# Attention value products on TensorE issued in two column halves around the second score matmul and the row-maximum matmul

A Trainium2 kernel in raw Bass, reviewed for correctness before it was run.

## The reference

~~~python
import numpy as np
import jax
import jax.numpy as jnp
def _softmax(x, axis=-1):
    return jax.nn.softmax(x, axis=axis)
def _gelu(x):
    return jax.nn.gelu(x, approximate=True)
def _silu(x):
    return jax.nn.silu(x)
def _sigmoid(x):
    return jax.nn.sigmoid(x)
def _layernorm(x, axis=-1, eps=1e-05):
    m = jnp.mean(x, axis=axis, keepdims=True)
    v = jnp.var(x, axis=axis, keepdims=True)
    return (x - m) / jnp.sqrt(v + eps)
def _scatter_add(tgt, idx, src, axis=0):
    return tgt.at[idx].add(src)
def _segment_sum(src, seg, n):
    return jax.ops.segment_sum(src, seg, n)
kernel_name = 'mk_macaron_d1_jaxref_r4_e17090'
def setup_inputs(seed: int=0):
    np.random.seed(seed)
    _w = jnp.asarray
    def _L0_attn_setup():
        import jax, jax.numpy as jnp
        import numpy as np
        H = 16
        def _alibi_slopes(n):
            start = 2.0 ** (-2.0 ** (-(np.log2(n) - 3)))
            return np.array([start * start ** i for i in range(n)], dtype=np.float32)
        key = jax.random.key(seed)
        ks = jax.random.split(key, 6)
        B, L, C = (2, 512, 256)
        scale = 0.02
        return {'q': jax.random.normal(ks[0], (B, L, C), dtype=jnp.float32), 'Wq': jax.random.normal(ks[1], (C, C), dtype=jnp.float32) * scale, 'Wk': jax.random.normal(ks[2], (C, C), dtype=jnp.float32) * scale, 'Wv': jax.random.normal(ks[3], (C, C), dtype=jnp.float32) * scale, 'Wo': jax.random.normal(ks[4], (C, C), dtype=jnp.float32) * scale, 'bo': jax.random.normal(ks[5], (C,), dtype=jnp.float32) * scale}
    _L0_attn_in = _L0_attn_setup()
    def _L0_ffn_setup():
        import jax, jax.numpy as jnp
        import numpy as np
        DIM = 256
        HIDDEN = 768
        SCALE = 1.0 / 127.0
        def _dequant(w_int, dtype):
            return w_int.astype(dtype) * jnp.asarray(SCALE, dtype)
        key = jax.random.key(seed)
        k_x, k_g, k_u, k_d = jax.random.split(key, 4)
        x = jax.random.normal(k_x, (4, 512, DIM), dtype=jnp.float32)
        w_gate = jax.random.randint(k_g, (HIDDEN, DIM), -127, 128, dtype=jnp.int32)
        w_up = jax.random.randint(k_u, (HIDDEN, DIM), -127, 128, dtype=jnp.int32)
        w_down = jax.random.randint(k_d, (DIM, HIDDEN), -127, 128, dtype=jnp.int32)
        return {'x': x, 'w_gate': w_gate, 'w_up': w_up, 'w_down': w_down}
    _L0_ffn_in = _L0_ffn_setup()
    _d = {'L0_attn_q': _L0_attn_in['q'], 'L0_attn_Wq': _L0_attn_in['Wq'], 'L0_attn_Wk': _L0_attn_in['Wk'], 'L0_attn_Wv': _L0_attn_in['Wv'], 'L0_attn_Wo': _L0_attn_in['Wo'], 'L0_attn_bo': _L0_attn_in['bo'], 'L0_ffn_w_gate': _L0_ffn_in['w_gate'], 'L0_ffn_w_up': _L0_ffn_in['w_up'], 'L0_ffn_w_down': _L0_ffn_in['w_down']}
    _x0 = _d['L0_attn_q']
    _d['L0_attn_q'] = jax.random.normal(jax.random.fold_in(jax.random.key(seed), 1), (8, 512, 256), dtype=_x0.dtype)
    del _x0
    return _d
def reference(L0_attn_q, L0_attn_Wq, L0_attn_Wk, L0_attn_Wv, L0_attn_Wo, L0_attn_bo, L0_ffn_w_gate, L0_ffn_w_up, L0_ffn_w_down):
    def _L0_attn_ref(q, Wq, Wk, Wv, Wo, bo):
        import jax, jax.numpy as jnp
        import numpy as np
        H = 16
        def _alibi_slopes(n):
            start = 2.0 ** (-2.0 ** (-(np.log2(n) - 3)))
            return np.array([start * start ** i for i in range(n)], dtype=np.float32)
        B, L, C = q.shape
        D = C // H
        inv_sqrt_d = jnp.asarray(D, q.dtype) ** (-0.5)
        def proj(x, W):
            return (x @ W.T).reshape(B, L, H, D).transpose(0, 2, 1, 3)
        qh, kh, vh = (proj(q, Wq), proj(q, Wk), proj(q, Wv))
        pos = jnp.arange(L)
        rel = jnp.abs(pos[None, :] - pos[:, None]).astype(q.dtype)
        slopes = jnp.asarray(_alibi_slopes(H), dtype=q.dtype)
        bias = (-slopes)[:, None, None] * rel
        scores = jnp.einsum('bhld,bhsd->bhls', qh, kh) * inv_sqrt_d + bias[None]
        attn = jax.nn.softmax(scores, axis=-1)
        out = jnp.einsum('bhls,bhsd->bhld', attn, vh)
        out = out.transpose(0, 2, 1, 3).reshape(B, L, C)
        return out @ Wo.T + bo
    def _L0_ffn_ref(x, w_gate, w_up, w_down):
        import jax, jax.numpy as jnp
        import numpy as np
        DIM = 256
        HIDDEN = 768
        SCALE = 1.0 / 127.0
        def _dequant(w_int, dtype):
            return w_int.astype(dtype) * jnp.asarray(SCALE, dtype)
        wg = _dequant(w_gate, x.dtype)
        wu = _dequant(w_up, x.dtype)
        wd = _dequant(w_down, x.dtype)
        gate = jnp.einsum('bsd,hd->bsh', x, wg)
        up = jnp.einsum('bsd,hd->bsh', x, wu)
        h = jax.nn.silu(gate) * up
        return jnp.einsum('bsh,dh->bsd', h, wd)
    x = L0_attn_q
    x = x + 0.5 * _L0_ffn_ref(_layernorm(x, axis=-1), L0_ffn_w_gate, L0_ffn_w_up, L0_ffn_w_down)
    x = x + _L0_attn_ref(_layernorm(x, axis=-1), L0_attn_Wq, L0_attn_Wk, L0_attn_Wv, L0_attn_Wo, L0_attn_bo)
    x = x + 0.5 * _L0_ffn_ref(_layernorm(x, axis=-1), L0_ffn_w_gate, L0_ffn_w_up, L0_ffn_w_down)
    return x
_drawn_inputs = setup_inputs
def setup_inputs(seed=0):
    import zlib
    import numpy as np
    out = dict(_drawn_inputs(seed))
    spreads = {}
    factors = {'L0_attn_Wq': 35.652,
     'L0_attn_Wk': 35.332,
     'L0_attn_Wv': 34.73,
     'L0_attn_Wo': 34.803,
     'L0_attn_bo': 64.0}
    for name, (base, spread) in spreads.items():
        noise = np.random.default_rng([zlib.crc32(name.encode()), seed]).standard_normal(out[name].shape)
        drawn = base * np.exp(spread * noise) if base else spread * noise
        out[name] = jnp.asarray(drawn.astype(out[name].dtype))
    for name, factor in factors.items():
        out[name] = (out[name] * factor).astype(out[name].dtype)
    return out
~~~

## The kernel before

This version passed the check below.

Parts that the change does not touch are left out, as marked.

~~~python
from contextlib import ExitStack
import numpy as np
import concourse.bass as bass
from concourse import mybir
F32 = mybir.dt.float32
F32R = mybir.dt.float32r
I32 = mybir.dt.int32
ALU = mybir.AluOpType
ACT = mybir.ActivationFunctionType
P = 128
B, L, C = 8, 512, 256
H, D = 16, 16
FF = 768
TT = L // P
KC = C // P
FT = FF // P
QH = 4
NQ = H // QH
STEPS = 2 * TT
NSEG = 6
HALVES = (0, 43, 85)
TERMS = 3
ROW_BIAS = TERMS * D
ROW_MAX = ROW_BIAS + 2 * NSEG
ROWS = ROW_MAX + 2
GROUP = 64
NP = H // 2
CHUNKS = 2
MOVES = 16 * 2 * TERMS
DEQ = float(np.float32(1.0 / 127.0))
EXACT = 4096.0
EPS = 1e-5
MAGIC = float(0x5F3759DF)
NEWTON = 3
LINKS = 3 + 3 * NEWTON
LN_OPS = TT + TT + LINKS
# ... lines 37 to 39 left out
def head_of(n, j, i):
    return QH * n + j + 2 * i
HEADS_IN_ORDER = [head_of(n, j, i) for n in range(NQ) for j in range(2) for i in range(2)]
SLOPE_UNITS = [float(slopes()[0]), 1.0]
def tables():
# ... lines 45 to 53 left out
    qb = np.zeros((2, 2 * NSEG, NP, L), np.float32)
    for n in range(NQ):
        for j in range(2):
            for i in range(2):
# ... lines 58 to 62 left out
    for e in range(2):
        at = e * P + np.arange(P)
        far = np.abs(at - centre[half[at] // 2])
        over = (half[at][None, :] == half[at][:, None]) & (far[None, :] > far[:, None])
        excess = np.where(over, 2.0 * np.abs(at[None, :] - at[:, None]), 0.0)
        by_head = -slopes().astype(np.float64)[HEADS_IN_ORDER]
        diag[:, e] = np.exp(by_head[None, :, None] * excess[:, None, :])
    scale = np.array([D ** -0.5 / np.float32(SLOPE_UNITS[p % 2]) for p in range(P)], np.float32).reshape(P, 1)
    return {"q_bias": qb, "k_bias": kb, "diag_table": diag, "eye_table": np.eye(P, dtype=np.float32), "q_scale": scale}
FILLS = {
    (0, 1): "xt0_next", (0, 3): "xt1_next", (0, 4): "max1", (0, 5): "heads3_prev", (0, 7): "qk0_next",
    (1, 1): "turn0_prev", (1, 3): "qk1_next", (1, 4): "max2", (1, 5): "heads0", (1, 7): "qk2_next",
    (2, 1): "turn1_prev", (2, 3): "v0_next", (2, 4): "max3", (2, 5): "heads1", (2, 7): "qk3_next",
    (3, 1): "v1_next", (3, 3): "out0_prev", (3, 4): "max0_next", (3, 5): "heads2", (3, 7): "out1_prev",
}
ALL_FILLS = list(FILLS.values())
BANKS_BEFORE = {"qk0_next": 4, "qk1_next": 5, "v0_next": 4, "v1_next": 5, "qk2_next": 4, "qk3_next": 5, "max0_next": 4}
FILLS_BEFORE = list(BANKS_BEFORE)
FIRST_ROWS_AT = {2: range(0, 2), 3: range(2, TT)}
FIRST_TURN_AT = (4, 1)
FIRST_AT = {(4, 4): "qk0_next", (4, 5): "qk1_next", (5, 0): "v0_next", (5, 1): "v1_next", (5, 2): "qk2_next", (5, 3): "qk3_next"}
FIRST_MAX_AT = {(B - 3, 5): range(0, 2), (B - 2, 0): range(2, 4), (B - 2, 2): range(4, 6), (B - 2, 4): range(6, 8),
                (B - 2, 5): range(8, 10), **{(B - 1, f): range(2 * f + 10, 2 * f + 12) for f in range(FT)}}
FIRST_MAX_DOWN = {2: range(22, 24), 4: range(24, 26)}
FIRST_V = 5
LAST_BLOCKS_AT = {(2, 3): 0, (2, 6): 1, (3, 1): 2, (3, 3): 3}
APPLY_AT = {(1, 2): 0, (1, 4): 1, (1, 6): 2, (2, 2): 3}
FIRST_ROWS_C_AT = {(1, 3): 0, (1, 6): 1, (2, 3): 2, (3, 1): 3}
PLACE_AT = {(3, 4): 0, (3, 5): 1, (3, 6): 2}
DIVIDE_LATER, SPLIT_LATER = 2, 2
FIRST_FILLS = [f for f in ALL_FILLS if not f.endswith("_prev")]
LAST_FILLS = [f for f in ALL_FILLS if not f.endswith("_next") or f.startswith("xt")]
TAIL_FILLS = ["heads3_prev", "turn0_prev", "turn1_prev", "out0_prev", "out1_prev"]
TAIL_AT = {(0, 1): "heads3_prev", (1, 1): "turn0_prev", (1, 4): "turn1_prev", (2, 1): "out0_prev", (2, 4): "out1_prev"}
IN_ORDER = ([(-1, f) for f in FILLS_BEFORE] + [(0, f) for f in FIRST_FILLS] +
            [(b, f) for b in range(1, B - 1) for f in ALL_FILLS] +
            [(B - 1, f) for f in LAST_FILLS] + [(B, f) for f in TAIL_FILLS])
MAX_TILES = 2 * NQ * STEPS
MAX_LEAD = 26
def max_tiles_at(b, step):
    made = MAX_LEAD + 2 * step
    return range(made, min(made + 2, MAX_TILES) if b == B - 1 else made + 2)
SPLIT_POOL, SPLIT_DVE, HEADS, OUT = ("qk", "turn"), ("xt",), ("heads",), ("out",)
SPLIT = SPLIT_POOL + SPLIT_DVE
STAGED = SPLIT + HEADS + OUT
def count_before(b, name, kinds):
    return len([f for _, f in IN_ORDER[:IN_ORDER.index((b, name))] if f.startswith(kinds)])
def fill_no(b, name):
    return count_before(b, name, ("",))
def slot_of(b, name):
    return count_before(b, name, STAGED) % 2
def two_before(b, name):
    staged = [(c, f) for c, f in IN_ORDER if f.startswith(STAGED)]
    i = staged.index((b, name))
    return staged[i - 2] if i >= 2 else None
def build_program(nc, d_x, d_wgu, d_wdn, d_watt, d_bo, d_qb, d_kb, d_diag, d_eye, d_scale, d_out):
    d_qrows = nc.dram_tensor("q_rows_scratch", (2, 2 * NSEG, NP, L), F32).ap()
    d_krows = nc.dram_tensor("k_rows_scratch", (ROWS - ROW_BIAS, L), F32).ap()
    with ExitStack() as ctx:
        def sem(name):
            return ctx.enter_context(nc.semaphore(name))
        cursor = [-(-nc.sbuf_base // 32) * 32]
        def sb(name, shape, dt=F32, at=None):
            size = 4 * int(np.prod(shape[1:]))
            offset = cursor[0] if at is None else at
            if at is None:
                cursor[0] += -(-size // 32) * 32
            assert offset + size <= nc.sbuf_usable_end
            return nc.alloc_sbuf_tensor_at(name, shape, dt, offset=offset)
        def here():
            return cursor[0]
        x_sb = sb("x_sb", [P, B * TT * C])
        wgu_r = sb("wgu_r", [P, KC, 2 * FF], F32R, at=here())
        wgu = sb("wgu", [P, KC, 2 * FF])
        wdn_r = sb("wdn_r", [P, FT, C], F32R, at=here())
        wdn = sb("wdn", [P, FT, C])
        wqkv = sb("wqkv", [P, 2, KC, 3 * C], F32R)
        wo = sb("wo", [P, 2, KC, C], F32R)
        bo = sb("bo", [P, C])
        eye = sb("eye", [P, P])
        diag = sb("diag", [P, 2, H, P])
        q_scale = sb("q_scale", [P, 1])
        q_aug = [sb(f"q_aug{side}", [P, NP, L], F32R) for side in range(2)]
        wgu_i = sb("wgu_i", [P, KC, 2 * FF], I32, at=here())
        wdn_i = sb("wdn_i", [P, FT, C], I32, at=here() + 4 * KC * 2 * FF)
        k_aug0 = sb("k_aug0", [P, NP, L], F32R)
        v_aug = sb("v_aug", [P, TT, H, 2 * D])
        xn = sb("xn", [P, TT, C])
        xnt = sb("xnt", [P, 2, KC, L], F32R)
        row_max = sb("row_max", [P, 2, 2, 2, TT])
        max_in = sb("max_in", [P, 2, 2, 2, TT])
        den = sb("den", [P, 2, TT, QH, 1])
        stats = sb("stats", [P, 2, TT, 6])
        mean_var = sb("mean_var", [P, 2, TT, 2])
# ... lines 157 to 170 left out
        cursor[0] = own
        probs = sb("probs", [P, 2, QH, L])
        k_aug = [k_aug0, sb("k_aug1", [P, NP, L], F32R)]
        v_new = sb("v_new", [P, TT, C])
        max_row = sb("max_row", [2 * TT * QH, P], F32R)
        cursor[0] = max(here(), ffn_end)
        parts = sb("parts", [P, 2, 2, L], F32R)
        heads_t = sb("heads_t", [P, L])
        heads = sb("heads", [P, TT, C])
        att_t = sb("att_t", [P, 2, KC, L], F32R)
        stage = sb("stage", [P, 2, L])
        ps = ctx.enter_context(nc.psum_tensor("ps", [P, 8, L], F32))
        scores_at, max_at, pv, misc = 0, 4, ps[:, 6, :], 7
        gate_at, up_at, turn_at, y_at = 0, 2, 4, 6
        def first(b):
# ... lines 186 to 188 left out
        def bank_of(b, name):
            return ps[:, BANKS_BEFORE[name] if b < 0 else misc, :]
        x_in = [sem(f"x_loaded{b}") for b in range(B)]
        gu_in = [sem(f"gu_in{k}") for k in range(KC)]
# ... lines 193 to 214 left out
        st_done, exp_done, fixed = sem("st_done"), sem("exp_done"), sem("fixed")
        pv_done, heads_t_ready, den_ready, v_ready = (sem(n) for n in ("pv_done", "heads_t_ready", "den_ready", "v_ready"))
        block = ctx.enter_context(nc.Block())
        def wait(eng, s, value):
# ... lines 219 to 225 left out
        def fills_of(b):
            return FIRST_FILLS if first(b) else LAST_FILLS if last(b) else ALL_FILLS
        def x_of(b, tile, n=1):
            at = b * (TT * C) + tile * C
            return x_sb[:, bass.ds(at, n * C)]
        def fill_parts(b, name):
            base = name.split("_")[0]
            seq = b + 1 if name.endswith("_next") else b - 1 if name.endswith("_prev") else b
            return seq, base[:-1], int(base[-1])
        def hi_and_lo(name):
            base = name.split("_")[0]
            kind, part = base[:-1], int(base[-1])
            if kind == "qk":
                return parts[:, part % 2, 0, :], parts[:, part % 2, 1, :]
            to = xnt if kind == "xt" else att_t
            return to[:, 0, part, :], to[:, 1, part, :]
        @block.sync
        def _(sp):
# ... lines 244 to 267 left out
            def move_rows(b, name):
# ... lines 269 to 272 left out
                for i in range(2):
                    for term, half in enumerate((0, 0, 1) if is_k else (0, 1, 0)):
                        at = i * GROUP + term * D
                        to = (k_aug if is_k else q_aug)[seq % 2][at:at + D, pairs, :].bitcast(F32)
                        sp.dma_start(to.rearrange("p q t -> p (q t)"),
                                     parts[i * GROUP:(i + 1) * GROUP, is_k, half, :].bitcast(F32)
# ... lines 279 to 293 left out
            for b in range(B):
                move_max(b, "max1")
                if not last(b):
                    wait(sp, st_done, b * (NQ * STEPS))
                    move_rows(b, "qk0_next")
                move_max(b, "max2")
# ... lines 300 to 313 left out
        def _(pool):
            pool.wait_ge(w_seen, KC + 2)
            nc.gpsimd.partition_all_reduce(w_top[:, :], w_max[:, KC + 1:KC + 2], P, bass.bass_isa.ReduceOp.max).then_inc(w_reduced, 1)
            def lay_ones():
                pool.wait_ge(w_ready, KC + 1)
                nc.gpsimd.memset(v_aug[:], 1.0).then_inc(ones_set, 1)
                pool.wait_ge(ones_set, 1)
            def split_hidden(w, b):
# ... lines 322 to 334 left out
                if w == 0 and b == FIRST_V:
                    pool.wait_ge(drained, fill_no(-1, "v1_next") + 1)
                    for quad in range(3):
                        place_v(0, quad)
            def place_v(b, quad):
                nc.gpsimd.tensor_copy(
                    v_aug[:, :, quad * QH:(quad + 1) * QH, 0:D],
                    v_new[:, :, quad * QH * D:(quad + 1) * QH * D].rearrange("p t (g d) -> p t g d", g=QH),
                ).then_inc(v_ready, 1)
            def split(b, name):
# ... lines 345 to 360 left out
            pool.wait_ge(att_in, 16 * 2)
            def add_bo(b, tiles):
                if first(b):
                    pool.wait_ge(first_rows_ready, TT)
# ... lines 365 to 368 left out
            add_bo(0, range(TT))
            def turn(b):
                for n in range(NQ):
                    for s in range(STEPS):
                        kt, pair = s // 2, s % 2
                        g = b * (NQ * STEPS) + n * STEPS + s
                        if (n, s) == (0, 3) and not first(b):
                            pool.wait_ge(pv_done, b * (NQ * TT))
                        if (n, s) in PLACE_AT and not last(b):
                            pool.wait_ge(pv_done, b * (NQ * TT) + (PLACE_AT[n, s] + 1) * TT)
                            pool.wait_ge(drained, fill_no(b, "v1_next") + 1)
                        pool.wait_ge(exp_done, g + 1)
# ... lines 381 to 396 left out
        def _(act):
# ... lines 398 to 435 left out
            def empty(b, name):
# ... lines 437 to 449 left out
                elif kind == "v":
                    if not (isinstance(seq, int) and seq == 0):
                        act.wait_ge(v_ready, NQ * seq)
                    nc.scalar.copy(v_new[:, 2 * part:2 * part + 2, :],
                                   bank.rearrange("p (t c) -> p t c", t=2)).then_inc(drained, 1)
                elif kind == "max":
                    quad_no = seq * NQ + part
                    wait(act, max_moved, quad_no * (16 * 2))
                    nc.scalar.copy(max_row[:, :], bank[0:2 * TT * QH, 0:P]).then_inc(drained, 1)
            def round_hi(b, name):
                seq, kind, part = fill_parts(b, name)
# ... lines 461 to 473 left out
            drain(-1, "max0_next")
            def take_heads(quad_no):
                act.wait_ge(pv_done, (quad_no + 1) * TT)
                nc.scalar.copy(heads_t[:, :], pv).then_inc(heads_t_ready, 1)
            def turn(b):
                for n in range(NQ):
                    for s in range(STEPS):
# ... lines 481 to 488 left out
                        act.wait_ge(st_done, g + 1)
                        wait(act, pv_done, quad_no * TT + kt - 1)
                        at = scores_at + 2 * pair
                        nc.scalar.activation(probs[:, kt % 2, 2 * pair:2 * pair + 2, :], ps[:, at:at + 2, :],
# ... lines 493 to 503 left out
        def _(dve):
# ... lines 505 to 512 left out
            def ln_links(at, slots, which):
                these = slice(slots[0], slots[-1] + 1)
                v, y, t = var[:, these, :], rstd[:, these, :], newton[:, these, :]
                for link in which:
# ... lines 517 to 527 left out
                    else:
                        ins = nc.vector.scalar_tensor_tensor(y, t, 1.5, y, ALU.add, ALU.mult)
                    ins.then_inc(ln_step, 1)
            def ln_apply(at, b, tiles):
                for tile in tiles:
                    dve.wait_ge(ln_step, at + LINKS)
                    nc.vector.tensor_scalar(xn[:, tile, :], x_of(b, tile), mean_var[:, 0, tile, 0:1],
                                            rstd[:, 0, tile:tile + 1], ALU.subtract, ALU.mult).then_inc(xn_ready, 1)
            def keep(at, b, slot):
                for to, of in ((kept_mean, mean_var[:, slot, :, 0]), (kept_rstd, rstd[:, slot, :])):
                    dve.wait_ge(ln_step, at + LINKS)
                    nc.vector.tensor_scalar(to[:, bass.ds(b * TT, TT)], of, 1.0, None, ALU.mult).then_inc(kept, 1)
            def apply_kept(b, tiles):
                for tile in tiles:
                    dve.wait_ge(kept, 2 * (b + 1))
                    at = b * TT + tile
                    nc.vector.tensor_scalar(xn[:, tile, :], x_of(b, tile), kept_mean[:, bass.ds(at, 1)],
                                            kept_rstd[:, bass.ds(at, 1)], ALU.subtract, ALU.mult).then_inc(xn_ready, 1)
            def first_rows_kept(tiles):
                for tile in tiles:
                    dve.wait_ge(kept, 2)
# ... lines 549 to 628 left out
            def split_weights():
# ... lines 630 to 632 left out
                nc.vector.tensor_tensor(wo[:, 1, :, :], w_att[:, :, 3 * C:4 * C], wo[:, 0, :, :].bitcast(F32),
                                        ALU.subtract).then_inc(watt_ready, 1)
            def row_maxima(b, tiles):
                for tile in tiles:
                    quad, u = tile // (2 * STEPS), tile % (2 * STEPS)
# ... lines 638 to 641 left out
                    if u == 2 * STEPS - 1:
                        negate(b * NQ + quad, quad % 2)
            def negate(quad_no, slot):
                dve.wait_ge(s1_used, (quad_no + 1) * (2 * STEPS))
                m = row_max[:, slot].rearrange("p i j t -> p i (j t)")
                hi, lo = (max_in[:, :, part].rearrange("p i j t -> p i (j t)") for part in range(2))
                nc.vector.tensor_scalar(hi.bitcast(F32R), m, -1.0, None, ALU.mult).then_inc(neg_hi, 1)
                dve.wait_ge(neg_hi, quad_no + 1)
                nc.vector.scalar_tensor_tensor(lo, m, -1.0, hi, ALU.mult, ALU.subtract).then_inc(neg_ready, 1)
            dve.wait_ge(x_in[0], 16)
            for tile in range(TT):
# ... lines 653 to 656 left out
            def largest(column, weights):
                nc.vector.tensor_reduce(w_max[:, column:column + 1], weights, mybir.AxisListType.X, ALU.max,
                                        apply_absolute_value=True).then_inc(w_seen, 1)
            dve.wait_ge(gu_in[0], 16)
            largest(0, wgu_i[:, 0, :])
# ... lines 662 to 684 left out
            def split(b, name):
                hi, lo = hi_and_lo(name)
                dve.wait_ge(split_hi, count_before(b, name, SPLIT) + 1)
                nc.vector.tensor_tensor(lo, stage[:, slot_of(b, name), :], hi.bitcast(F32), ALU.subtract
                                        ).then_inc(done[SPLIT_DVE], 1)
            def divide(b, name):
                seq, kind, part = fill_parts(b, name)
                got = stage[:, slot_of(b, name), :].rearrange("p (t g d) -> p t g d", t=TT, g=QH)
                dve.wait_ge(drained, fill_no(b, name) + 1)
                nc.vector.reciprocal(den[:, part % 2, :, :, :], got[:, :, :, D:D + 1]).then_inc(den_ready, 1)
                dve.wait_ge(den_ready, seq * NQ + part + 1)
                nc.vector.tensor_tensor(
                    heads[:, :, part * QH * D:(part + 1) * QH * D].rearrange("p t (g d) -> p t g d", g=QH),
                    got[:, :, :, 0:D], den[:, part % 2, :, :, :].to_broadcast([P, TT, QH, D]), ALU.mult
                ).then_inc(done[HEADS], 1)
            def first_rows(step):
# ... lines 701 to 709 left out
                elif step == 2:
                    ln_links(at, (0,), range(4, LINKS))
                else:
                    ln_apply(at, 0, range(TT))
            def last_blocks(step):
# ... lines 715 to 722 left out
                elif step == 2:
                    ln_links(a_done + 2 * TT, (0, 1), range(2, 7))
                else:
                    ln_links(a_done + 2 * TT, (0, 1), range(7, LINKS))
                    keep(a_done + 2 * TT, B - 2, 1)
                    keep(a_done + 2 * TT, B - 1, 0)
            def turn(b):
                for n in range(NQ):
                    for s in range(STEPS):
                        tiles = max_tiles_at(b, n * STEPS + s)
                        row_maxima(b, tiles[:1])
                        name = FILLS.get((n, s - DIVIDE_LATER))
                        if name in fills_of(b) and name.startswith(HEADS):
                            divide(b, name)
                        name = FILLS.get((n, s - SPLIT_LATER))
                        if name in fills_of(b) and name.startswith(SPLIT_DVE):
                            split(b, name)
# ... lines 740 to 743 left out
                        if b + 2 == B and (n, s) in FIRST_ROWS_C_AT:
                            first_rows(FIRST_ROWS_C_AT[n, s])
                        row_maxima(b, tiles[1:])
            turns(dve, turn)
            for tile in range(TT):
                ln_stats(0, 1, tile)
# ... lines 750 to 752 left out
        def _(pe):
            def matmul(out, lhs, rhs, start, stop, **k):
                return nc.tensor.matmul(out, lhs, rhs, start=start, stop=stop, **k)
            def turn_x(w, b):
                s = ffn[w]
                pe.wait_ge(xn_ready, TT * (2 * B + b if w == 1 else b + 1))
                if w == 1:
                    wait(pe, s["xnt_ready"], 2 * b - 2)
                else:
                    wait(pe, s["xnt_ready"], 2 * b)
                for k in range(KC):
                    for t in range(TT):
                        ins = nc.tensor.transpose(ps[:, turn_at + k, t * P:(t + 1) * P],
                                                  xn[:, t, k * P:(k + 1) * P], eye[:])
                    ins.then_inc(s["turned"], 1)
            def split_products(out, lhs, lhs_at, rhs, rhs_at, halves=range(KC)):
                for k in halves:
                    for a, c in ((0, 0), (0, 1), (1, 0)):
                        ins = matmul(out, lhs[:, a, k, lhs_at], rhs[:, c, k, rhs_at], (k, a, c) == (0, 0, 0),
                                     (k, a, c) == (KC - 1, 1, 0))
                return ins
            def fill(b, name, halves=(0, 1)):
                at = fill_no(b, name)
                seq, kind, part = fill_parts(b, name)
                tiles = [t for half in halves for t in (2 * half, 2 * half + 1)]
                bank = bank_of(b, name)
                bank_tiles = bank.rearrange("p (t c) -> p t c", t=2)
                if halves[0] == 0:
                    wait(pe, drained, at if b >= 0 or kind == "max" else at - 1)
                rows_of = xnt if b >= 0 else att_t
                if kind == "xt":
                    if halves[0] == 0:
                        pe.wait_ge(xn_ready, TT * (B + seq))
                    for t in tiles:
                        ins = nc.tensor.transpose(bank[:, t * P:(t + 1) * P], xn[:, t, part * P:(part + 1) * P], eye[:])
                elif kind == "qk":
                    if name == "qk0_next":
                        if b < 0:
                            pe.wait_ge(first_split, KC)
                            pe.wait_ge(watt_ready, 2)
                        else:
                            wait_done(pe, b, "xt1_next")
                    w0 = (part % 2) * C + (part // 2) * P
                    ins = split_products(bank, wqkv, slice(w0, w0 + P), rows_of, slice(0, L), halves)
                elif kind == "v":
                    for t in halves:
                        tok = (2 * part + t) * P
                        ins = split_products(bank_tiles[:, t, :], rows_of, slice(tok, tok + P), wqkv, slice(2 * C, 3 * C))
                elif kind == "max":
                    if halves[0] == 0:
                        pe.wait_ge(neg_ready, seq * NQ + part + 1)
                        if b < 0:
                            pe.wait_ge(s1_used, FIRST_MAX_DOWN[2][0])
                    if halves[0] == 0:
                        ins = nc.tensor.transpose(bank[0:2 * TT * QH, 0:P], max_in[:].rearrange("p i o j t -> p (i o j t)"), eye[:])
                elif kind == "heads":
                    if halves[0] == 0:
                        pe.wait_ge(heads_t_ready, seq * NQ + part + 1)
                    for t in tiles:
                        ins = nc.tensor.transpose(bank[:, t * P:(t + 1) * P], heads_t[:, t * P:(t + 1) * P], eye[:])
                elif kind == "turn":
                    if halves[0] == 0:
                        wait_done(pe, *((seq, "heads1") if part == 0 else (b, "heads3_prev")))
                    for t in tiles:
                        ins = nc.tensor.transpose(bank[:, t * P:(t + 1) * P], heads[:, t, part * P:(part + 1) * P], eye[:])
                elif kind == "out":
                    if name == "out0_prev":
                        wait_done(pe, b, "turn1_prev")
                    for t in halves:
                        tok = (2 * part + t) * P
                        ins = split_products(bank_tiles[:, t, :], att_t, slice(tok, tok + P), wo, slice(0, C))
                if halves[-1] == 1 and kind != "max":
                    ins.then_inc(filled, 1)
                if halves[0] == 0 and kind == "max":
                    ins.then_inc(filled, 1)
            def scores_for_max(b, tiles):
                for tile in tiles:
                    quad, u = (tile // (2 * STEPS)) % NQ, tile % (2 * STEPS)
                    seq = b + tile // MAX_TILES
                    pair, t, rows = 2 * quad + u // STEPS, (u % STEPS) // 2, (1 - u % 2) * GROUP
                    if u == 0 and quad == 0 and seq < 2:
                        pe.wait_ge(aug_in[seq], 16 * 4)
                    if u == 0 and quad % 2 == 0:
                        for moved in rows_moved:
                            pe.wait_ge(moved, (seq * CHUNKS + quad // 2 + 1) * MOVES)
                    if seq == 0 and tile < 2:
                        pe.wait_ge(drained, fill_no(-1, "qk3_next") + 1)
# ... lines 840 to 842 left out
                    matmul(max_bank(tile), q_aug[seq % 2][rows:rows + ROW_MAX, pair, t * P:(t + 1) * P],
                           k_aug[seq % 2][rows:rows + ROW_MAX, pair, :], True, True).then_inc(s1_done, 1)
            def ffn_turn(w, b):
                s = ffn[w]
                if w == 0:
                    pe.wait_ge(s["xnt_ready"], 2 * b + 2)
                else:
                    wait(pe, s["xnt_ready"], 2 * b)
                either(lambda weights, r: gate_up(weights[0], r, w, b))
# ... lines 852 to 861 left out
            def turn_first_rows():
                pe.wait_ge(first_rows_ready, TT)
                for k in range(KC):
                    for t in range(TT):
                        ins = nc.tensor.transpose(ps[:, turn_at + k, t * P:(t + 1) * P],
                                                  heads[:, t, k * P:(k + 1) * P], eye[:])
                    ins.then_inc(first_turned, 1)
            def gate_up(weights, dtype, w, b):
                s = ffn[w]
                for f in range(FT):
                    wait(pe, s["hid_ready"], FT * b + f - 1)
                    for which, at, done in ((0, gate_at, "gate_done"), (1, up_at, "up_done")):
                        w0 = which * FF + f * P
                        for k in range(KC):
                            for part in range(2):
                                moving = xnt[:, part, k, :]
                                ins = matmul(ps[:, at + f % 2, :], weights[:, k, w0:w0 + P],
                                             moving if dtype == F32R else moving.bitcast(F32),
                                             k == 0 and part == 0, k == KC - 1 and part == 1)
                        ins.then_inc(s[done], 1)
                    if w == 1 and (b, f) in TAIL_AT:
                        wait(pe, s["y_used"], 2 * b)
                        fill(B, TAIL_AT[b, f])
                    if w == 0 and (b, f) == FIRST_TURN_AT:
                        turn_first_rows()
                    if w == 0 and (b, f) in FIRST_AT:
                        fill(-1, FIRST_AT[b, f])
                    if w == 0 and (b, f) in FIRST_MAX_AT:
                        scores_for_max(0, FIRST_MAX_AT[b, f])
            def down(weights, dtype, w, b):
                s = ffn[w]
                for f in range(FT):
                    if f == 3 and not last(b):
                        if w == 0:
                            wait(pe, drained, len([at for at in FIRST_AT if at[0] <= b]))
                            wait(pe, s1_used, sum(len(tiles) for at, tiles in FIRST_MAX_AT.items() if at[0] <= b))
                        turn_x(w, b + 1)
                    if w == 0 and last(b):
                        if f == 0:
                            fill(-1, "max0_next")
                        if f in FIRST_MAX_DOWN:
                            scores_for_max(0, FIRST_MAX_DOWN[f])
                    for part in range(2):
                        pe.wait_ge(s["hid_lo" if part else "hid_hi"], FT * b + f + 1)
                        for t in range(TT):
                            out = ps[:, y_at + t // 2, (t % 2) * C:(t % 2 + 1) * C]
                            tokens = hid_r[:, part, f, t * P:(t + 1) * P]
                            ins = matmul(out, tokens if dtype == F32R else tokens.bitcast(F32), weights[:, f, :],
                                         f == 0 and part == 0 and t % 2 == 0, f == FT - 1 and part == 1,
                                         skip_group_check=True)
                            if f == FT - 1 and part == 1 and t % 2 == 1:
                                ins.then_inc(s["y_done"], 1)
            pe.wait_ge(eye_in, 16)
            turn_x(0, 0)
            pe.wait_ge(w_ready, KC + 1)
            pe.wait_ge(beyond_ready, 1)
            general = pe.value_load(beyond[0:1, 0:1], min_val=0, max_val=1)
            turns(pe, lambda b: ffn_turn(0, b))
            def weigh_values(quad_no, quad, kt, seq):
                pe.wait_ge(fixed, quad_no * STEPS + 2 * kt + 2)
                if kt == 0:
                    pe.wait_ge(v_ready, seq * NQ + quad + 1)
                    wait(pe, heads_t_ready, quad_no)
                for g in range(QH):
                    ins = matmul(pv[32 * g:32 * g + 32, :], v_aug[:, kt, quad * QH + g, :], probs[:, kt % 2, g, :],
                                 kt == 0, kt == TT - 1, skip_group_check=True)
                ins.then_inc(pv_done, 1)
            def scores(b, n, s, i):
                kt, pair = s // 2, s % 2
                rows = slice(i * GROUP, i * GROUP + ROWS)
                return matmul(ps[:, scores_at + 2 * pair + i, :], k_aug[b % 2][rows, 2 * n + pair, kt * P:(kt + 1) * P],
                              q_aug[b % 2][rows, 2 * n + pair, :], True, True)
            def turn(b):
                for n in range(NQ):
                    for s in range(STEPS):
                        quad_no = b * NQ + n
                        g = quad_no * STEPS + s
                        if s == 0:
                            pe.wait_ge(max_moved, (quad_no + 1) * (16 * 2))
                        wait(pe, exp_done, g - 1)
                        tiles = max_tiles_at(b, n * STEPS + s)
                        name = FILLS.get((n, s))
                        scores(b, n, s, 0)
                        if not tiles:
                            scores(b, n, s, 1).then_inc(st_done, 1)
                        scores_for_max(b, tiles[:1])
                        if s % 2 == 0:
                            if name in fills_of(b):
                                fill(b, name)
                            if s >= 4:
                                weigh_values(quad_no, n, (s - 4) // 2, b)
                            elif not (first(b) and n == 0):
                                weigh_values(quad_no - 1, (n - 1) % NQ, s // 2 + 2, b)
                        elif name in fills_of(b):
                            if first(b) and (n, s) == (0, 1):
                                pe.wait_ge(ffn[0]["y_used"], 2 * B)
                            fill(b, name)
                        if tiles:
                            scores(b, n, s, 1).then_inc(st_done, 1)
                        scores_for_max(b, tiles[1:])
            for b in range(B):
                turn(b)
            for kt in range(TT - 2, TT):
                weigh_values(B * NQ - 1, NQ - 1, kt, B - 1)
            pe.wait_ge(exp_done, B * NQ * STEPS)
            turns(pe, lambda b: ffn_turn(1, b))
def kernel(**inputs):
    import concourse.bacc as bacc
    from concourse.bass_utils import run_bass_kernel_spmd
    def laid(a):
        return np.ascontiguousarray(a)
    by_row = [head_of(2 * c + q // 2, q % 2, i) * D + d
              for c in range(CHUNKS) for i in range(2) for d in range(D) for q in range(NP // CHUNKS)]
    by_head = [h * D + d for h in HEADS_IN_ORDER for d in range(D)]
    x = np.asarray(inputs["L0_attn_q"])
    arrays = {
        "x_in": laid(x.reshape(B, TT, P, C).transpose(0, 2, 1, 3)).reshape(B, P, TT * C),
        "w_gate_up": laid(np.concatenate([np.asarray(inputs["L0_ffn_w_gate"]).T,
                                          np.asarray(inputs["L0_ffn_w_up"]).T], axis=1)),
        "w_down": laid(np.asarray(inputs["L0_ffn_w_down"]).T),
        "w_att": laid(np.concatenate([np.asarray(inputs["L0_attn_Wq"]).T[:, by_row], np.asarray(inputs["L0_attn_Wk"]).T[:, by_row],
                                      np.asarray(inputs["L0_attn_Wv"]).T[:, by_head],
                                      np.asarray(inputs["L0_attn_Wo"]).T[by_head, :]], axis=1)),
        "b_out": laid(np.asarray(inputs["L0_attn_bo"]).reshape(1, C)),
        **tables(),
    }
    nc = bacc.Bacc("TRN2", target_bir_lowering=False, num_devices=1, dynamic_dma_scratch_size=4096)
    args = [nc.dram_tensor(n, a.shape, mybir.dt.from_np(a.dtype), kind="ExternalInput").ap() for n, a in arrays.items()]
    args.append(nc.dram_tensor("x_out", (B, P, TT * C), F32, kind="ExternalOutput").ap())
    build_program(nc, *args)
    out = run_bass_kernel_spmd(nc, [arrays], core_ids=[0]).results[0]["x_out"]
    return laid(out.reshape(B, P, TT, C).transpose(0, 2, 1, 3)).reshape(B, L, C)
~~~

## The change

The change gives TensorE some independent work to do just before a step whose fill is a transpose. At even steps where a row-maximum tile exists and the next step's fill is an `xt`, `turn` or `heads` transpose, the probabilities-times-values product is split by output columns. Columns 0 to 255 are issued where the whole product stood before, and columns 256 to 511 go after the second score matmul and the second row-maximum matmul. `pv_done` moves to the end of the second half, so its consumers still see one increment per key tile.

~~~diff
--- before.py
+++ after.py
@@ -104,8 +104,9 @@
     return range(made, min(made + 2, MAX_TILES) if b == B - 1 else made + 2)
 SPLIT_POOL, SPLIT_DVE, HEADS, OUT = ("qk", "turn"), ("xt",), ("heads",), ("out",)
 SPLIT = SPLIT_POOL + SPLIT_DVE
 STAGED = SPLIT + HEADS + OUT
+TURNS = ("xt", "turn", "heads")
 def count_before(b, name, kinds):
     return len([f for _, f in IN_ORDER[:IN_ORDER.index((b, name))] if f.startswith(kinds)])
 def fill_no(b, name):
     return count_before(b, name, ("",))
@@ -916,17 +917,19 @@
             pe.wait_ge(w_ready, KC + 1)
             pe.wait_ge(beyond_ready, 1)
             general = pe.value_load(beyond[0:1, 0:1], min_val=0, max_val=1)
             turns(pe, lambda b: ffn_turn(0, b))
-            def weigh_values(quad_no, quad, kt, seq):
+            def weigh_values(quad_no, quad, kt, seq, cols=((0, L),)):
                 pe.wait_ge(fixed, quad_no * STEPS + 2 * kt + 2)
                 if kt == 0:
                     pe.wait_ge(v_ready, seq * NQ + quad + 1)
                     wait(pe, heads_t_ready, quad_no)
-                for g in range(QH):
-                    ins = matmul(pv[32 * g:32 * g + 32, :], v_aug[:, kt, quad * QH + g, :], probs[:, kt % 2, g, :],
-                                 kt == 0, kt == TT - 1, skip_group_check=True)
-                ins.then_inc(pv_done, 1)
+                for lo, hi in cols:
+                    for g in range(QH):
+                        ins = matmul(pv[32 * g:32 * g + 32, lo:hi], v_aug[:, kt, quad * QH + g, :],
+                                     probs[:, kt % 2, g, lo:hi], kt == 0 and lo == 0, kt == TT - 1, skip_group_check=True)
+                if cols[-1][1] == L:
+                    ins.then_inc(pv_done, 1)
             def scores(b, n, s, i):
                 kt, pair = s // 2, s % 2
                 rows = slice(i * GROUP, i * GROUP + ROWS)
                 return matmul(ps[:, scores_at + 2 * pair + i, :], k_aug[b % 2][rows, 2 * n + pair, kt * P:(kt + 1) * P],
@@ -947,19 +950,26 @@
                         scores_for_max(b, tiles[:1])
                         if s % 2 == 0:
                             if name in fills_of(b):
                                 fill(b, name)
+                            in_halves = tiles and FILLS[n, s + 1].startswith(TURNS)
                             if s >= 4:
-                                weigh_values(quad_no, n, (s - 4) // 2, b)
+                                values = (quad_no, n, (s - 4) // 2, b)
                             elif not (first(b) and n == 0):
-                                weigh_values(quad_no - 1, (n - 1) % NQ, s // 2 + 2, b)
+                                values = (quad_no - 1, (n - 1) % NQ, s // 2 + 2, b)
+                            else:
+                                values = ()
+                            if values:
+                                weigh_values(*values, ((0, L // 2),) if in_halves else ((0, L),))
                         elif name in fills_of(b):
                             if first(b) and (n, s) == (0, 1):
                                 pe.wait_ge(ffn[0]["y_used"], 2 * B)
                             fill(b, name)
                         if tiles:
                             scores(b, n, s, 1).then_inc(st_done, 1)
                         scores_for_max(b, tiles[1:])
+                        if s % 2 == 0 and in_halves and values:
+                            weigh_values(*values, ((L // 2, L),))
             for b in range(B):
                 turn(b)
             for kt in range(TT - 2, TT):
                 weigh_values(B * NQ - 1, NQ - 1, kt, B - 1)
~~~

## The check

The check is the build for the chip, then a run in the instruction-level simulator with its race detector on. The run must end, and the outputs must be finite and agree with the reference within bounds. The ways it can end:

A. it passes
B. a data race: two accesses to the same memory (SBUF, PSUM or DRAM) that nothing orders, a PSUM bank conflict among them
C. a semaphore race: a wait that different increments can meet, or an increment or clear that is not ordered with a wait and can change what the wait sees
D. deadlock or hang: instructions wait on each other for ever, whether the build finds the cycle, the simulator stops, or the run times out
E. NaN or inf turns up in an output or on the way
F. wrong values: finite, but they differ from the reference by more than the check allows
G. a read of memory that was never written or still holds another tile's data, or an access out of bounds
H. the build refuses the kernel: no space, an operand or instruction that the hardware rules do not allow, or a check of the builder such as low-precision accumulation
I. the chip stops the program with an error

## The review, before the run

**PSUM accumulation in `pv` (bank 6).** This is the first risk. The start flag is now `kt == 0 and lo == 0`, so at `kt == 0` the second half runs without start. The Trainium skill's PSUM page says a starting matmul clears the written bits of the whole 2 KiB bank in the quadrants it writes.

Each `g` writes `pv[32 * g:32 * g + 32, ...]`, which is exactly one quadrant. The four first-half matmuls therefore clear all 512 columns of all four quadrants. The second half finds clear bits and overwrites, and later `kt` accumulate in both halves.

The unchanged `down` already relies on this with `t % 2 == 0` in its start flag. Between the halves TensorE writes only a score bank (0–3) and a max bank. `max_at = 4` and the bank map leave two for the maxima, 4 and 5. Nothing touches bank 6, and `skip_group_check=True` is kept.

**Counts of `pv_done`.** The first half has `cols[-1][1] == 256` and does not increment; the second ends at `L` and does. An unsplit call has `((0, L),)` and increments once. That is one per `kt`, four per quad, as before.

**`probs` reuse.** ScalarE waits `quad_no * TT + kt - 1` before it rewrites `probs[:, kt % 2]`. That count now includes the second half of the product two key tiles back. Both halves wait on `fixed`.

**`pv` read, `heads_t`, `v_aug`.** `take_heads` waits `(quad_no + 1) * TT`. The next `kt == 0` first half waits `heads_t_ready`. GpSimd's `place_v` waits are on `pv_done`. All stay ordered.

**Python paths.** `FILLS[n, s + 1]` exists for every even `s`, since 1, 3, 5 and 7 are all keys. Halves occur at `s = 4` for every `n`, at `s = 0` for `n = 0, 1, 2`, and at `(0, 2)`. `values = ()` covers the first block's `(0, 0)` and `(0, 2)`. In the last block `26 + 2 * step` reaches 64 at step 19, so later steps have empty `tiles` and issue whole products. The two trailing `weigh_values` calls are whole.

**Deadlock.** This is the new edge. The `pv_done` that the same step's exp needs now follows `scores_for_max(b, tiles[1:])`. With two max banks, tile T+1 needs VectorE to have consumed T-1, the last act of its previous step. So VectorE must finish step s-1 without needing ScalarE past exp(s).

- `s = 2, n = 0`: VectorE's step 1 has no divide and no split.
- `s = 0`: VectorE's step 7 divides the `heads` fill of step 5. TensorE's step-7 fill waits for that drain before `st_done`, so the drain precedes exp(7).
- `s = 4`: VectorE's step 3 splits only `xt0`, at `n = 0`. Its fill was at step 1, and TensorE's step-3 fill already needs it drained. `split_hi` must come before exp(4); a two-step lag in `SPLIT_LATER` fits that.
- `rows_moved` waits fire at `u == 0`. That means 26 + 2·step is a multiple of 16, so steps 3, 11, 19 and 27, all odd. They never stand between the halves.
- GpSimd's `(0, 3)` wait needs the product finished at `(0, 2)`, which depends only on earlier work.

**`st_done` earlier relative to `pv`.** Its visible consumers are exp and the row moves, which concern scores. Exp waits for `pv_done` separately.

**Numerics and shapes.** Output columns are independent and each keeps its `kt` order, so values do not change. The operands are [128, 32] and [128, 256] fp32, inside one bank.

The least trusted place is the `s = 4, n = 0` chain, because the position of `round_hi` in ScalarE's loop is among the lines left out.

Chances: A 89%, B 2%, C 1%, D 4%, E 0.5%, F 2%, G 0.5%, H 0.5%, I 0.5%.

Forecast: A.

## The result

The version passed the check. It also gave the right result on a Trainium2 chip.

## An earlier try

An earlier version of this change produced NaN or inf:

~~~text
NonfiniteError: den_70 has 1984 nonfinite elements, 6.0546875%
~~~

From that version to this one:

~~~diff
--- before.py
+++ after.py
@@ -920,19 +920,19 @@
             turns(pe, lambda b: ffn_turn(0, b))
             def weigh_values(quad_no, quad, kt, seq, cols=((0, L),)):
                 pe.wait_ge(fixed, quad_no * STEPS + 2 * kt + 2)
                 if kt == 0:
                     pe.wait_ge(v_ready, seq * NQ + quad + 1)
                     wait(pe, heads_t_ready, quad_no)
                 for lo, hi in cols:
                     for g in range(QH):
                         ins = matmul(pv[32 * g:32 * g + 32, lo:hi], v_aug[:, kt, quad * QH + g, :],
-                                     probs[:, kt % 2, g, lo:hi], kt == 0, kt == TT - 1, skip_group_check=True)
+                                     probs[:, kt % 2, g, lo:hi], kt == 0 and lo == 0, kt == TT - 1, skip_group_check=True)
                 if cols[-1][1] == L:
                     ins.then_inc(pv_done, 1)
             def scores(b, n, s, i):
                 kt, pair = s // 2, s % 2
                 rows = slice(i * GROUP, i * GROUP + ROWS)
                 return matmul(ps[:, scores_at + 2 * pair + i, :], k_aug[b % 2][rows, 2 * n + pair, kt * P:(kt + 1) * P],
                               q_aug[b % 2][rows, 2 * n + pair, :], True, True)
             def turn(b):
                 for n in range(NQ):
~~~

## Which parts matter

Each of these was run through the same check:

- the change without its part at lines 925 to 928 (from `for g in range(QH):`) of the kernel before: failed with a data race ("RaceCondition: Single-core race (core 0) / WRITE(probs_85) without proper synchronization with prior op READ(probs_85) which is PE instruction #949, but this WRITE is only synchronized with PE instructions through #947. / Prior Instruction I-8652 :  PE Matmult wait:S[v_ready]>=1 out=[dt.float32@ps_set+3072:[[4096, 32], [1, 512]]] in=[dt.float32@probs_85_set:[[4096, 128], [1, 512]], dt.float32@v_aug_65_set:[[2048, 128], [1, 32]]] start_tensor_calc=True stop_tensor_calc=False tile_size=(128, 32) tile_position=(0, 0) ")

## Why

Two things carry the change: one start in each quadrant of the bank, and one `pv_done` per key tile. The runs bear on both.

**Start flag in bank 6.** A product is split at `kt == 0` only when `s == 4`. Every `FILLS[n, 5]` is a `heads` fill, so this happens for all four quads of blocks 0 to 6 and for quads 0 and 1 of the last block.

The Trainium skill's PSUM page says a starting matmul clears the written bits, not the data, over the whole 2 KiB bank in each quadrant it writes. With `kt == 0 and lo == 0`, the first half's start for `pv[32 * g:32 * g + 32, lo:hi]` clears all 512 columns. The second half finds clear bits and overwrites the previous quad's values, and `kt` 1 to 3 add in both halves.

The earlier try had `kt == 0` on both halves and differs in nothing else. Its second start clears the bits of columns 0 to 255 just after they were written. The `kt == 1` product, issued whole at `s == 6`, then overwrites those columns instead of adding, so queries 0 to 255 lose keys 0 to 127. That run failed with nonfinite elements in `den_70`.

The likely path is the ones column of `v_aug`. Its row in `pv` is the softmax denominator, and `nc.vector.reciprocal(den[:, part % 2, :, :, :], ...)` inverts it. A query whose weight lies almost wholly in key tile 0 is left with a sum at or near zero. The message names only `den_70`, so this last step is inferred.

**`pv_done` and `probs`.** ScalarE rewrites `probs[:, kt % 2]` after `wait(act, pv_done, quad_no * TT + kt - 1)`. In a split step `st_done` is raised by the second score matmul, before the second half. It therefore no longer covers the product, and the `pv_done` wait has to. The guard `if cols[-1][1] == L` withholds the increment until the second half.

Without the new loop body, `weigh_values` ignores `cols`, so each split step issues the whole product twice and increments twice. The reported read waits `S[v_ready]>=1` with `start_tensor_calc=True`. By `seq * NQ + quad + 1` that is sequence 0, quad 0, `kt == 0`, at step (0, 4). In that step's code order come the first call, the second score matmul, one row-maximum matmul and then the second call.

ScalarE's write for `kt == 2` needs `pv_done` at 0·4 + 2 − 1 = 1, and the first call already supplies it. The second call's read of `probs[:, 0]` is left unordered, which is the race reported.

That run removed the loop and the guard together. A split loop that increments after each half was not run; by the same count it would let ScalarE write under the second half. At `kt == 3`, which is split at (0, 2), it would also let `take_heads` copy `pv` too early.

**Waits between the halves.** `scores_for_max(b, tiles[1:])` now stands before the increment that the same step's exp needs. The passing run shows no cycle there.

**Not settled.** The 6.0546875% implies a base of 32768 elements, while `den` holds 128·2·4·4 = 4096, so the affected share is unclear. No run shows whether the split saves time.

## On a chip

The version also gave the right result on a Trainium2 chip, so clearing the whole bank from a 256-column start holds there for this kernel, as the skill's PSUM page says. That page also says the chip raises no error when one start clears another group's bits, so a later edit run on a chip has to be compared with a reference. Nothing shown gives the speed on the chip.

## The review in hindsight

The forecast was right. The deciding step was working out that the four first-half matmuls "clear all 512 columns of all four quadrants", so the second half must run without start. The earlier try fails on exactly that flag. The count of `pv_done` as one per `kt`, tied to the rewrite of `probs`, was the other load-bearing step, and the run without the loop body confirms it.

There are two small slips. The review says the `rows_moved` waits "fire at `u == 0`" at steps 3, 11, 19 and 27. The code also asks `quad % 2 == 0`, so tile numbers must be multiples of 32, which leaves steps 3 and 19. Both are odd, so the conclusion stands. For `s = 0` the review leans on TensorE's step-7 fill, but `LAST_FILLS` leaves out `qk0_next` and `qk2_next`, so in the last block nothing is filled at (0, 7) and (1, 7), just before the split steps (1, 0) and (2, 0). There the argument has a gap; the passing run shows no hang.

The review also did not follow what a wrong start flag would do downstream. The earlier try was reported for nonfinite values rather than for finite wrong ones, probably because the lost key tile reaches a reciprocal.

## What to carry to other kernels

When an accumulating matmul is split by columns inside one PSUM bank and later matmuls still add to every piece, only the first piece issued in each quadrant may carry the start flag, because a start clears the written bits of the whole bank in the quadrants it writes. Count the completion increments again after the split: one per unit the consumers count, placed on the last piece. When part of the work moves behind another semaphore's increment, check that a wait on the work's own semaphore still protects each operand that is written again.
